# A change to a kernel

A Trainium2 kernel in raw Bass. Each change is traced through the code before it is run; then its result is given, and at the end why.

## The inputs

From the reference program:

~~~python
kernel_name = 'mk_conv_seq_d1_conv_nchw128_b465c2'
~~~

The reference program's inputs, by name, type and shape:

~~~text
x: float32 [32, 128, 28, 28]
L0_conv_conv_w: float32 [8, 128, 128, 3, 3]
L0_conv_conv_b: float32 [8, 128]
L0_conv_ih_w1: float32 [32, 128]
L0_conv_ih_b1: float32 [32]
L0_conv_ih_w2: float32 [384, 32]
L0_conv_ih_b2: float32 [384]
L0_conv_hh_w1: float32 [32, 128]
L0_conv_hh_b1: float32 [32]
L0_conv_hh_w2: float32 [384, 32]
L0_conv_hh_b2: float32 [384]
~~~

## The kernel

This version passes the check below. Parts that the changes do not touch are left out, as marked.

~~~python
import concourse.bass as bass
from concourse import mybir
from contextlib import ExitStack
B, C, H, W, L, R = 32, 128, 28, 28, 8, 32
PIX = H * W
HALF = W // 2
ROW = W + 2
STAGES = 4
ITERS = B + STAGES - 1
# ... lines 10 to 33 stand in the diff
        if task.looped:
            total = total + (task.i - LOOP_FROM) * sum(weight(t) for t in tasks_of(LOOP_FROM))
        else:
# ... lines 37 to 46 stand in the diff
def attending(task):
    return before(task, lambda t: int(t.layer > 0))
def made_before(task, own):
    return 1 + before(task, lambda t: own(t) + int(starts_image(t))) + int(starts_image(task))
# ... lines 51 to 95 stand in the diff
    table, count, per_loop, loop_base = {}, 0, 0, 0
# ... lines 97 to 105 stand in the diff
            per_loop = count - loop_base
    return table, loop_base, per_loop
PASSES, LOOP_BASE, PER_LOOP = pass_table()
def pass_number(kind, task):
    if not task.looped:
        return PASSES[kind, task.i, task.half, task.stage]
# ... lines 112 to 118 stand in the diff
    with ExitStack() as ctx:
        def sb(name, shape, dt=f32):
            return ctx.enter_context(nc.sbuf_tensor(name, shape, dt))
        def ps(name):
# ... lines 123 to 140 stand in the diff
        scratch = hist_all[:, sum(KEEP[:4]):sum(KEEP)].rearrange("p s n -> p (s n)")
        at = 0
        gathered = scratch[:, at:at + TERMS * 128].rearrange("p (t o) -> p t o", t=TERMS)
        middle, outer, half_middle = (scratch[:, at + (TERMS + k) * 128:at + (TERMS + k + 1) * 128] for k in range(3))
        at += (TERMS + 3) * 128
# ... lines 146 to 150 left out
        relu_out = sb("relu_out", [128, 2, H, W])
        x_in = sb("x_in", [128, PIX])
        x_out = sb("x_out", [128, PIX])
        state = sb("state", [128, STAGES, 3, L])
        pix_sum = sb("pix_sum", [128, 2, 1])
        query = sb("query", [128, 2, 1])
        products = sb("products", [128, 2, L])
        neg_max = sb("neg_max", [128, 2, 1])
        weights = sb("weights", [128, 2, L])
        weight_sum = sb("weight_sum", [128, 2, 1])
        inv_sum = sb("inv_sum", [128, 2, 1])
        factors = sb("factors", [128, 2, L])
        pooled_terms = sb("pooled_terms", [128, 2, L])
        pooled = sb("pooled", [128, 2, 1])
# ... lines 165 to 179 left out
        SEQ = 15
        conv_ps = [ps("conv_ps0"), ps("conv_ps1"), ps("conv_ps2")]
        prep_ps = conv_ps[2]
        side_ps = ps("side_ps")
        score_ps = side_ps[:, 0, 0:L]
# ... lines 185 to 194 left out
        w_lo_done = sem("w_lo_done")
# ... lines 196 to 201 left out
        pair_taken = sem("pair_taken")
# ... lines 203 to 205 left out
        w_gathered = sem("w_gathered")
        w_formed = sem("w_formed")
        prep_link = sem("prep_link")
        relu_done = sem("relu_done")
        query_ready = sem("query_ready")
        products_ready = sem("products_ready")
        scores_ready = sem("scores_ready")
        max_ready = sem("max_ready")
        exp_ready = sem("exp_ready")
        pooled_ready = sem("pooled_ready")
        attended = sem("attended")
        state_ready = sem("state_ready")
        link = sem("link")
# ... lines 219 to 224 left out
        pass_done = sem("pass_done")
# ... lines 226 to 230 left out
        out_stored = sem("out_stored")
        block = ctx.enter_context(nc.Block())
        def lane(task):
            return (task.i - task.stage) % STAGES
# ... lines 235 to 241 stand in the diff
        def parities(ap):
# ... lines 243 to 253 stand in the diff
            return feeding(Task(i - 1, 1, 0)) - 1 if not isinstance(i, int) or i else 0
        def image_terms(i):
            return forming(Task(i - 1, 1, 0)) - 1 if not isinstance(i, int) or i else 0
        def last_reader(stage, i, half):
            if half:
# ... lines 259 to 262 left out
        def wait_buffer_free(eng, stage, i, half):
# ... lines 264 to 267 left out
        def _(sp):
# ... lines 269 to 285 left out
            def iteration(i):
                if not isinstance(i, int) or i + 1 < B:
                    sp.wait_ge(operand_ready, image_operand(i) + 1)
                    sp.dma_start(x_in[:, :], x[i + 1].rearrange("c h w -> c (h w)")).then_inc(x_loaded, 16)
                if isinstance(i, int) and i < STAGES - 1:
                    for l in (2 * i + 2, 2 * i + 3):
                        sp.wait_ge(w_transposed, 3 * (l - 1))
                        sp.dma_start(w_raw[:, l % 2, :], conv_w[l].rearrange("o i a b -> o (i a b)")).then_inc(
                            w_loaded[l % 2], 16)
                if not isinstance(i, int) or i >= STAGES - 1:
                    sp.wait_ge(attended, attending(Task(i, 1, STAGES - 1)) + 1)
                    sp.dma_start(out[i - (STAGES - 1)].rearrange("c h w -> c (h w)"), x_out[:, :]).then_inc(
                        out_stored, 16)
# ... lines 299 to 304 left out
            sp.wait_ge(out_stored, 16 * B)
        @block.tensor
        def _(pe):
            pe.wait_ge(ident_set, 2)
            pe.wait_ge(consts_loaded, 16 * 9)
            nc.tensor.transpose(side_ps[:, 0, 2 * R:2 * R + L], conv_bias_raw, identity[0:L, 0:L])
            nc.tensor.transpose(side_ps[:, 0, 0:2 * R], w1_raw, identity[0:2 * R, 0:2 * R]).then_inc(
                setup_transposed, 1)
# ... lines 313 to 322 stand in the diff
                    if n >= 2:
                        pe.wait_ge(w_lo_done, n - 1)
                    for k in range(3):
                        last = nc.tensor.transpose(prep_ps[:, n % 2, k * 128:(k + 1) * 128], raw[:, 3 * r + k, :],
# ... lines 327 to 339 stand in the diff
                    pe.wait_ge(pair_taken, before(u, pairwise) + 1)
                else:
                    pe.wait_ge(sums_ready, before(u, pairwise) + 1)
            def conv(t, first, end):
                if first == end:
                    return
                l, at = t.layer, 0
                hi, lo = op_hi[t.stage], op_lo[t.stage]
                if first == 0:
                    pe.wait_ge(operand_ready, number(t) + 1)
# ... lines 350 to 379 left out
            def scores(t):
                n = attending(t)
                pe.wait_ge(products_ready, n + 1)
                if t.looped or n >= 1:
                    pe.wait_ge(exp_ready, n)
                nc.tensor.matmul(score_ps[:, 0:t.layer], score_ones[:, :], products[:, two(t), 0:t.layer],
                                 start=True, stop=True).then_inc(scores_ready, 1)
            def gate_first(kind, t):
                d, l = pass_number(kind, t), t.layer
                apart(pe, t)
                if kind == "seq":
# ... lines 391 to 397 stand in the diff
                    pe.wait_ge(gates_tanh, d)
                nc.tensor.matmul(hid_ps[0:R, cols], w1[:, 0:R], rhs, start=True, stop=True).then_inc(hid_mm, 1)
            def gate_second(kind, t):
                d, l = pass_number(kind, t), t.layer
                m = l if kind == "seq" else l + 1
                cols = slice(SEQ, SEQ + 1) if kind == "seq" else slice(0, 2 * l)
                pe.wait_ge(hid_relu, d + 1)
                for g in range(GATES):
                    mm = nc.tensor.matmul(gate_ps[:, g, cols], w2[:, g * 128:(g + 1) * 128], hidden[:, m, cols],
                                          start=True, stop=True)
                mm.then_inc(gates_mm, 1)
            def hidden_state(m):
# ... lines 410 to 452 stand in the diff
            nc.scalar.activation(w1[:, :], side_ps[:, 0, 0:2 * R], ACT.Copy).then_inc(setup_copied, 1)
            nc.scalar.activation(conv_bias[:, :], side_ps[:, 0, 2 * R:2 * R + L], ACT.Copy).then_inc(setup_copied, 1)
# ... lines 455 to 459 left out
            def prepare(l):
                for r in range(3):
# ... lines 462 to 468 stand in the diff
                        nc.scalar.activation(gathered[:, 3, :], taps[:, 0, :], ACT.Copy)
                        nc.scalar.activation(middle, taps[:, 1, :], ACT.Copy).then_inc(w_gathered, 1)
                        act.wait_ge(w_formed, n + 1)
                        nc.scalar.activation(w_hi[l][:, r:3 * TERMS:3, :], gathered, ACT.Copy).then_inc(w_hi_done, 1)
                    else:
                        nc.scalar.activation(w_hi[l][:, 3 * r:3 * r + 3, :], taps, ACT.Copy).then_inc(w_hi_done, 1)
            def hidden_state(m):
# ... lines 476 to 492 stand in the diff
                act.wait_ge(max_ready, attending(t) + 1)
                nc.scalar.activation(weights[:, two(t), 0:t.layer], score_ps[:, 0:t.layer], ACT.Exp,
                                     bias=neg_max[:, two(t), :],
                                     accum_out=weight_sum[:, two(t), :]).then_inc(exp_ready, 1)
            def edges(src_odd, src_even):
                nc.scalar.activation(terms[:, 3, :, 0:1], src_odd, ACT.Copy, scale=-1.0)
                nc.scalar.activation(terms[:, 2, :, HALF - 1:HALF], src_even, ACT.Copy, scale=-1.0).then_inc(
                    edges_ready, 1)
            def split_terms(k, stage, i, half):
                act.wait_ge(edges_ready, k + 1)
                act.wait_ge(terms_ready, k + 1)
                wait_buffer_free(act, stage, i, half)
                nc.scalar.activation(op_hi[stage][:, :, :, :], terms[:, :, :, :], ACT.Copy).then_inc(hi_ready, 1)
            def split_image(i):
                n = image_operand(i)
                act.wait_ge(x_loaded, 16 * i + 16)
                if not isinstance(i, int) or i:
                    act.wait_ge(operand_ready, n)
                rows = x_in[:, :].rearrange("p (h w) -> p h w", h=H)
                edges(rows[:, :, 1:2], rows[:, :, W - 2:W - 1])
                split_terms(image_terms(i), 0, i, 0)
            def split(t):
                n, stage = own_operand(t)
                apart(act, t)
                if t.layer:
                    act.wait_ge(attended, attending(t) + 1)
                else:
                    act.wait_ge(relu_done, number(t) + 1)
# ... lines 521 to 527 stand in the diff
                else:
                    wait_buffer_free(act, stage, i, half)
                    nc.scalar.activation(op_hi[stage][:, :, 1:W + 1], src, ACT.Copy).then_inc(hi_ready, 1)
            def take_m1(t):
                act.wait_ge(first_pair_done, before(t, pairwise) + 1)
                nc.scalar.activation(m1[:, :], conv_ps[banks_of(t)[0]][:, 0, 0:H * HALF], ACT.Copy).then_inc(
                    m1_ready, 1)
            def relu(t):
                n = number(t)
                if t.layer == 0:
# ... lines 538 to 593 stand in the diff
            nc.vector.memset(hidden[2 * R:KW, :, :], 1.0).then_inc(consts_set, 1)
            dve.wait_ge(consts_loaded, 16 * 9)
            nc.vector.tensor_scalar(w2[2 * R:KW, 0:256], w2[2 * R:KW, 0:256], 0.5, None, ALU.mult).then_inc(
                consts_set, 1)
# ... lines 598 to 604 stand in the diff
                        dve.wait_ge(prep_link, n + 1)
                        nc.vector.scalar_tensor_tensor(gathered[:, 0, :], outer, 0.5, half_middle,
                                                       ALU.mult, ALU.add)
                        nc.vector.scalar_tensor_tensor(gathered[:, 1, :], outer, 0.5, half_middle,
                                                       ALU.mult, ALU.subtract).then_inc(w_formed, 1)
                        src, rows = gathered, slice(r, 3 * TERMS, 3)
                    else:
                        src = prep_ps[:, n % 2, 0:384].rearrange("p (k o) -> p k o", k=3)
                        rows = slice(3 * r, 3 * r + 3)
                    dve.wait_ge(w_hi_done, n + 1)
                    nc.vector.tensor_tensor(w_lo[l][:, rows, :], src, w_hi[l][:, rows, :].bitcast(f32),
                                            ALU.subtract).then_inc(w_lo_done, 1)
            def form(n, odd, even):
                if not isinstance(n, int) or n:
                    dve.wait_ge(operand_ready, n)
                nc.vector.tensor_tensor(terms[:, 0], even, odd, ALU.add)
                nc.vector.tensor_tensor(terms[:, 1], odd, even, ALU.subtract)
                nc.vector.tensor_tensor(terms[:, 2, :, 0:HALF - 1], even[:, :, 1:HALF], even[:, :, 0:HALF - 1],
                                        ALU.subtract)
                nc.vector.tensor_tensor(terms[:, 3, :, 1:HALF], odd[:, :, 0:HALF - 1], odd[:, :, 1:HALF],
                                        ALU.subtract).then_inc(terms_ready, 1)
            def form_image(i):
                dve.wait_ge(x_loaded, 16 * i + 16)
                rows = x_in[:, :].rearrange("p (h w) -> p h w", h=H)
                form(image_operand(i), rows[:, :, 1:W:2], rows[:, :, 0:W:2])
            def rest_terms(n, stage):
                dve.wait_ge(hi_ready, n + 1)
                nc.vector.tensor_tensor(op_lo[stage][:, :, :, :], terms[:, :, :, :],
                                        op_hi[stage][:, :, :, :].bitcast(f32),
                                        ALU.subtract).then_inc(operand_ready, 1)
            def rest(t):
# ... lines 636 to 642 stand in the diff
                nc.vector.tensor_tensor(op_lo[stage][:, :, 1:W + 1], hist[t.layer][:, slot_of(t, t.layer)],
                                        op_hi[stage][:, :, 1:W + 1].bitcast(f32), ALU.subtract).then_inc(
# ... lines 645 to 736 stand in the diff
            pool.wait_ge(ident_set, 1)
            nc.gpsimd.affine_select(out=identity[:, :], in_=identity[:, :], compare_op=ALU.not_equal, fill=1.0,
# ... lines 739 to 742 left out
            def gate_pass(kind, t):
                d, l = pass_number(kind, t), t.layer
                m = l if kind == "seq" else l + 1
                cols = slice(SEQ, SEQ + 1) if kind == "seq" else slice(0, 2 * l)
                pool.wait_ge(gates_tanh, d + 1)
                nc.gpsimd.tensor_tensor(take[:, cols], gate_t[:, 0, cols], gate_t[:, 2, cols], ALU.mult).then_inc(
# ... lines 749 to 768 left out
                else:
                    mine = state[:, lane(t)]
                    nc.gpsimd.tensor_tensor(mine[:, 0:2, 0:l], mine[:, 0:2, 0:l],
                                            factor[:, cols].rearrange("p (a n) -> p a n", a=2), ALU.mult)
                    nc.gpsimd.tensor_tensor(mine[:, 2, 0:l], mine[:, 2, 0:l], factor[:, l:2 * l],
                                            ALU.mult).then_inc(pass_done, 1)
            def append(t):
                n, l, b = number(t), t.layer, two(t)
                mine = state[:, lane(t)]
                apart(pool, t)
                pool.wait_ge(query_ready, n + 1)
                nc.gpsimd.tensor_copy(mine[:, 0, l:l + 1], query[:, b, :])
                nc.gpsimd.tensor_copy(mine[:, 2, l:l + 1], ones16[:, 0:1])
                if l:
                    apart(pool, t)
                    pool.wait_ge(pooled_ready, attending(t) + 1)
                    nc.gpsimd.tensor_tensor(mine[:, 1, l:l + 1], pooled[:, b, :], query[:, b, :],
# ... lines 786 to 804 stand in the diff
    import numpy as np
    import concourse.bacc as bacc
# ... lines 807 to 810 left out
    for name in INPUTS:
        a = np.ascontiguousarray(inputs[name])
        arrays["in_" + name] = a
        args.append(nc.dram_tensor("in_" + name, a.shape, mb.dt.from_np(a.dtype), kind="ExternalInput").ap())
    args.append(nc.dram_tensor("out_0", (B, C, H, W), mb.dt.float32, kind="ExternalOutput").ap())
    conv_seq_kernel(nc, *args)
    return run(nc, [arrays], core_ids=[0]).results[0]["out_0"]
~~~

## The check

Each version is built for the chip and then run in the instruction-level simulator with its race detector on. The run must end, and the outputs must be finite and agree with the reference within bounds. A version can fail by a data race, a semaphore race, a deadlock, NaN or inf, wrong values, a read of memory that it has not written, or a refusal by the build. The simulator fills memory that was never written with NaN and refuses most reads of bytes that still belong to an earlier tile.

## Change 1, to the kernel above

~~~diff
--- before.py
+++ after.py
@@ -10,24 +10,28 @@
 LOOP_FROM, LOOP_TO = STAGES + 1, B - 1
 TAPS = 9
 TERMS = 4
-WINOGRAD = STAGES // 2 * 2
+PAIRWISE = (0, 2)
 GATES = 3
 KW = 2 * R + 2
-KEEP = [STAGES - t // 2 for t in range(L - 1)]
+KEEP = [STAGES + 1 - min(t, 1) - t // 2 for t in range(L - 1)]
+CUTS_DIRECT, CUTS_PAIRS = (3, 15, 48), (3, 15, 33)
+SLOTS = 2 * STAGES
 class Task:
     def __init__(self, i, half, stage):
         self.i, self.half, self.stage = i, half, stage
         self.layer = 2 * stage + half
         self.looped = not isinstance(i, int)
         self.gate_image = not self.looped and i == stage
-def stages_of(i):
-    if not isinstance(i, int):
-        return list(range(STAGES))
-    return [s for s in range(STAGES) if 0 <= i - s < B]
+        self.exists = self.looped or 0 <= i - stage < B
+    def back(self, k):
+        place = STAGES * self.half + self.stage - k
+        return Task(self.i + place // SLOTS, place % SLOTS // STAGES, place % STAGES)
+def slots_of(i):
+    return [Task(i, half, stage) for half in range(2) for stage in range(STAGES)]
 def tasks_of(i):
-    return [Task(i, half, s) for half in range(2) for s in stages_of(i)]
-def same_task(a, b):
-    return a.half == b.half and a.stage == b.stage
+    return [t for t in slots_of(i) if t.exists]
+def existing(task):
+    return task if task.exists and (task.looped or 0 <= task.i < ITERS) else None
 def before(task, weight):
     if task.looped or task.i >= LOOP_FROM:
         total = sum(weight(t) for i in range(LOOP_FROM) for t in tasks_of(i))
@@ -37,10 +41,11 @@
             total += sum(weight(t) for i in range(LOOP_FROM, task.i) for t in tasks_of(i))
     else:
         total = sum(weight(t) for i in range(task.i) for t in tasks_of(i))
-    for t in tasks_of(task.i):
-        if same_task(t, task):
+    for t in slots_of(task.i):
+        if t.half == task.half and t.stage == task.stage:
             break
-        total = total + weight(t)
+        if t.exists:
+            total = total + weight(t)
     return total
 def number(task):
     return before(task, lambda t: 1)
@@ -51,45 +56,30 @@
 def feeding(task):
     return made_before(task, lambda t: int(t.layer < L - 1))
 def forming(task):
-    return made_before(task, lambda t: int(t.layer + 1 < WINOGRAD))
+    return made_before(task, lambda t: int(feeds_pairs(t)))
 def starts_image(task):
     if task.half == 0 or (not task.looped and task.i + 1 >= B):
         return False
     return task.stage == 0
-def following(task):
-    mine = tasks_of(task.i)
-    at = [same_task(t, task) for t in mine].index(True)
-    if at + 1 < len(mine):
-        return mine[at + 1]
-    if not task.looped and task.i + 1 >= ITERS:
-        return None
-    return tasks_of(task.i + 1)[0]
-def preceding(task):
-    mine = tasks_of(task.i)
-    at = [same_task(t, task) for t in mine].index(True)
-    if at:
-        return mine[at - 1]
-    if not task.looped and task.i == 0:
-        return None
-    return tasks_of(task.i - 1)[-1]
-def prepared_in(task):
-    if task is None or task.looped or task.i >= STAGES - 1 or task.half == 0 or task.stage != stages_of(task.i)[0]:
+def prepared_in(slot):
+    if slot.looped or slot.i >= STAGES - 1:
         return ()
-    return 2 * task.i + 2, 2 * task.i + 3
+    if slot.stage == STAGES - 1:
+        return (2 * slot.i + 2 + slot.half,)
+    return (1,) if (slot.i, slot.half, slot.stage) == (0, 0, 1) else ()
 def pairwise(task):
-    return int(task.layer < WINOGRAD)
+    return int(task.stage in PAIRWISE)
+def feeds_pairs(task):
+    return task.layer < L - 1 and (task.layer + 1) // 2 in PAIRWISE
 def banks_of(task):
-    return ((0, 1), (2, 0), (1,), (2,))[task.stage]
-def adjacent(a, b):
-    return a is not None and b is not None and not a.looped and not b.looped and a.i - a.stage == b.i - b.stage
+    return (0, 1) if pairwise(task) else (2,)
 def own_passes(prev):
     if prev is None or not prev.gate_image:
         return []
     return [("seq", prev)] + ([("upd", prev)] if prev.layer else [])
-def ahead_pass(cur, prev, nxt):
-    if adjacent(prev, cur) and not cur.gate_image:
-        return "upd", cur
-    if cur is not None and nxt is not None and nxt.layer and not nxt.gate_image and not adjacent(cur, nxt):
+def ahead_pass(slot):
+    nxt = existing(slot.back(-1))
+    if nxt is not None and nxt.layer and not nxt.gate_image:
         return "upd", nxt
     return None
 def pass_table():
@@ -97,9 +87,9 @@
     for i in range(ITERS):
         if i == LOOP_FROM:
             loop_base = count
-        for t in tasks_of(i):
-            ahead = ahead_pass(t, preceding(t), following(t))
-            for kind, of in own_passes(preceding(t)) + ([ahead] if ahead else []):
+        for slot in slots_of(i):
+            ahead = ahead_pass(slot)
+            for kind, of in own_passes(existing(slot.back(1))) + ([ahead] if ahead else []):
                 table[kind, of.i, of.half, of.stage] = count
                 count += 1
         if i == LOOP_FROM:
@@ -112,7 +102,7 @@
     first = PASSES[kind, LOOP_FROM, task.half, task.stage]
     return first + (task.i - LOOP_FROM) * PER_LOOP
 def dve_links(t):
-    return 1 + t.layer if t.layer else 0
+    return 2 * t.layer
 def conv_seq_kernel(nc, x, conv_w, conv_b, ih_w1, ih_b1, ih_w2, ih_b2, hh_w1, hh_b1, hh_w2, hh_b2, out):
     f32, f32r = mybir.dt.float32, mybir.dt.float32r
     ALU, ACT, AX = mybir.AluOpType, mybir.ActivationFunctionType, mybir.AxisListType
@@ -123,18 +113,17 @@
             return ctx.enter_context(nc.psum_tensor(name, [128, 2, 512], f32))
         def sem(name):
             return ctx.enter_context(nc.semaphore(name))
-        sets = [3 * TERMS if l < WINOGRAD else TAPS for l in range(L)]
+        sets = [3 * TERMS if l // 2 in PAIRWISE else TAPS for l in range(L)]
         w_hi = [sb(f"w_hi{l}", [128, sets[l], 128], f32r) for l in range(L)]
         w_lo = [sb(f"w_lo{l}", [128, sets[l], 128], f32r) for l in range(L)]
         identity = sb("identity", [128, 128])
         conv_bias = sb("conv_bias", [128, L])
-        op_hi = [sb(f"op_hi{b}", [128, TERMS, H, HALF] if 2 * b < WINOGRAD else [128, H, ROW], f32r)
+        op_hi = [sb(f"op_hi{b}", [128, TERMS, H, HALF] if b in PAIRWISE else [128, H, ROW], f32r)
                  for b in range(STAGES)]
-        op_lo = [sb(f"op_lo{b}", [128, TERMS, H, HALF] if 2 * b < WINOGRAD else [128, H, ROW], f32r)
+        op_lo = [sb(f"op_lo{b}", [128, TERMS, H, HALF] if b in PAIRWISE else [128, H, ROW], f32r)
                  for b in range(STAGES)]
         terms = sb("terms", [128, TERMS, H, HALF])
         m1 = sb("m1", [128, H * HALF])
-        sums = sb("sums", [128, 2, H * HALF])
         hist_all = sb("hist_all", [128, sum(KEEP), PIX])
         hist = [hist_all[:, sum(KEEP[:t]):sum(KEEP[:t + 1])].rearrange("p s (h w) -> p s h w", h=H)
                 for t in range(L - 1)]
@@ -235,7 +224,7 @@
         def slot_of(task, t):
             return (task.i - task.stage) % KEEP[t] if KEEP[t] > 1 else 0
         def two(task):
-            return (task.stage if task.looped else number(task)) % 2
+            return task.stage % 2
         def apart(eng, task):
             if task.looped:
                 eng.wait_ge(consts_loaded, 16 * 9)
@@ -243,11 +232,16 @@
             return ap.rearrange("p h (q j) -> p q h j", q=2)
         def walk(body, eng):
             for i in range(LOOP_FROM):
-                body(i)
+                for slot in slots_of(i):
+                    body(slot)
             with eng.Fori(LOOP_FROM, LOOP_TO) as i:
-                body(i)
+                for slot in slots_of(i):
+                    body(slot)
             for i in range(LOOP_TO, ITERS):
-                body(i)
+                for slot in slots_of(i):
+                    body(slot)
+            for slot in slots_of(ITERS)[:3]:
+                body(slot)
         def own_operand(t):
             return feeding(t), (t.layer + 1) // 2
         def image_operand(i):
@@ -313,10 +307,10 @@
             for g in range(GATES):
                 last = nc.tensor.transpose(side_ps[0:2 * R, 1, g * 128:(g + 1) * 128], w2_raw[:, g, :], identity[:, :])
             last.then_inc(setup_transposed, 1)
-            def prepare(l, prev):
+            def prepare(l, slot):
                 pe.wait_ge(w_loaded[l % 2], 16 * (l // 2 + 1))
-                if prev is not None:
-                    pe.wait_ge(relu_done, number(prev) + 1)
+                if slot is not None and number(slot):
+                    pe.wait_ge(relu_done, number(slot))
                 raw = w_raw[:, l % 2, :].rearrange("o (i k) -> o k i", k=TAPS)
                 for r in range(3):
                     n = 3 * l + r
@@ -327,13 +321,13 @@
                                                    identity[:, :])
                     last.then_inc(w_transposed, 1)
             def wait_bank_free(t, part):
-                pair, u = banks_of(t)[part], preceding(t)
+                pair, u = banks_of(t)[part], t.back(1)
                 if pair == 2 and not t.looped and t.i < STAGES:
-                    pe.wait_ge(w_lo_done, 3 * min(L, 2 * (t.i + 1 + t.half)))
-                while u is not None and pair not in banks_of(u):
-                    u = preceding(u)
-                if u is None:
-                    return
+                    pe.wait_ge(w_lo_done, 3 * min(L, 2 * t.i + 2 + t.half))
+                while pair not in banks_of(u) or not u.exists:
+                    if not u.looped and u.i < 0:
+                        return
+                    u = u.back(1)
                 if not pairwise(u):
                     pe.wait_ge(relu_done, number(u) + 1)
                 elif banks_of(u).index(pair) == 0:
@@ -391,7 +385,7 @@
                     pe.wait_ge(query_ready, number(t) + 1)
                     cols, rhs = slice(SEQ, SEQ + 1), query[:, two(t), :]
                 else:
-                    before_it = Task(t.i if t.half else t.i - 1, 1 - t.half, t.stage if t.half else t.stage - 1)
+                    before_it = t.back(STAGES) if t.half else t.back(STAGES + 1)
                     pe.wait_ge(state_ready, number(before_it) + 1)
                     cols, rhs = slice(0, 2 * l), state[:, lane(t), 0:2, 0:l]
                 if t.looped or d >= 1:
@@ -410,43 +404,42 @@
                 pe.wait_ge(h_ready, m + 1)
                 nc.tensor.matmul(hid_ps[0:2 * R, :], w1[:, :], h_wide[:, :], start=True, stop=True).then_inc(hh_mm, 1)
                 pe.wait_ge(hh_relu, m + 1)
-            def slot(cur, prev, nxt):
-                alone = cur is None or adjacent(prev, cur) or (not cur.looped and cur.i == 1 and cur.half == 0
-                                                               and cur.stage == 0)
-                end = 0 if cur is None else 9 * TERMS if pairwise(cur) else 6 * TAPS
-                cut1, cut2 = (0, 0) if alone else (24, 32) if pairwise(cur) else (22, 40)
-                if not alone:
-                    conv(cur, 0, cut1)
-                for kind, t in own_passes(prev):
+            def step(slot):
+                cur, prev = existing(slot), existing(slot.back(1))
+                own, ahead = own_passes(prev), ahead_pass(slot)
+                if cur is not None:
+                    end = 9 * TERMS if pairwise(cur) else 6 * TAPS
+                    cuts = CUTS_PAIRS if pairwise(cur) else CUTS_DIRECT
+                    if not slot.looped and slot.i < STAGES:
+                        pe.wait_ge(w_lo_done, 3 * (cur.layer + 1))
+                    conv(cur, 0, cuts[0])
+                if ahead and not own:
+                    gate_first(*ahead)
+                if cur is not None:
+                    conv(cur, cuts[0], cuts[1])
+                if ahead and not own:
+                    gate_second(*ahead)
+                if cur is not None:
+                    conv(cur, cuts[1], cuts[2])
+                for kind, t in own:
                     gate_first(kind, t)
                     gate_second(kind, t)
                     if kind == "seq":
                         hidden_state(t.layer + 1)
                 if prev is not None and prev.layer:
                     scores(prev)
-                ahead = ahead_pass(cur, prev, nxt)
-                if ahead:
+                if ahead and own:
                     gate_first(*ahead)
-                if not alone:
-                    conv(cur, cut1, cut2)
-                if ahead:
                     gate_second(*ahead)
                 if cur is not None:
-                    conv(cur, cut2, end)
+                    conv(cur, cuts[2], end)
+                for l in prepared_in(slot):
+                    prepare(l, slot)
             pe.wait_ge(setup_copied, 4)
             pe.wait_ge(consts_set, 6)
             hidden_state(0)
-            for l in (0, 1):
-                prepare(l, None)
-            def iteration(i):
-                if isinstance(i, int) and i < STAGES:
-                    pe.wait_ge(w_lo_done, 6 * (i + 1))
-                for t in tasks_of(i):
-                    for l in prepared_in(t):
-                        prepare(l, preceding(t))
-                    slot(t, preceding(t), following(t))
-            walk(iteration, pe)
-            slot(None, tasks_of(ITERS - 1)[-1], None)
+            prepare(0, None)
+            walk(step, pe)
         @block.scalar
         def _(act):
             act.wait_ge(setup_transposed, 1)
@@ -462,7 +455,7 @@
                     n = 3 * l + r
                     act.wait_ge(w_transposed, n + 1)
                     taps = prep_ps[:, n % 2, 0:384].rearrange("p (k o) -> p k o", k=3)
-                    if l < WINOGRAD:
+                    if l // 2 in PAIRWISE:
                         if n:
                             act.wait_ge(w_lo_done, n)
                         nc.scalar.activation(gathered[:, 2, :], taps[:, 2, :], ACT.Copy)
@@ -476,17 +469,22 @@
                 act.wait_ge(hh_mm, m + 1)
                 nc.scalar.activation(hidden[R:2 * R, m, :], hid_ps[R:2 * R, :], ACT.Relu,
                                      bias=b1[R:2 * R, :]).then_inc(hh_relu, 1)
-            def gate_pass(kind, t):
-                d, l = pass_number(kind, t), t.layer
-                m = l if kind == "seq" else l + 1
-                cols = slice(SEQ, SEQ + 1) if kind == "seq" else slice(0, 2 * l)
+            def cols_of(kind, t):
+                return slice(SEQ, SEQ + 1) if kind == "seq" else slice(0, 2 * t.layer)
+            def gate_hidden(kind, t):
+                d, cols = pass_number(kind, t), cols_of(kind, t)
+                m = t.layer if kind == "seq" else t.layer + 1
                 act.wait_ge(hid_mm, d + 1)
                 nc.scalar.activation(hidden[0:R, m, cols], hid_ps[0:R, cols], ACT.Relu,
                                      bias=b1[0:R, :]).then_inc(hid_relu, 1)
+            def gate_tanh(kind, t):
+                d, cols = pass_number(kind, t), cols_of(kind, t)
                 act.wait_ge(gates_mm, d + 1)
                 if t.looped or d >= 1:
                     act.wait_ge(pass_done, d)
                 nc.scalar.activation(gate_t[:, :, cols], gate_ps[:, :, cols], ACT.Tanh).then_inc(gates_tanh, 1)
+            def gate_cell(kind, t):
+                d, cols = pass_number(kind, t), cols_of(kind, t)
                 act.wait_ge(cell_ready, d + 1)
                 nc.scalar.activation(cell_t[:, cols], cell[:, cols], ACT.Tanh, scale=0.25).then_inc(cell_tanh, 1)
             def exponentials(t):
@@ -521,7 +519,7 @@
                 src = hist[t.layer][:, slot_of(t, t.layer) if not t.looped else
                                     (t.i - t.stage + 2 * KEEP[t.layer]) % KEEP[t.layer]]
                 i, half = (t.i, 1) if t.half == 0 else (t.i + 1, 0)
-                if t.layer + 1 < WINOGRAD:
+                if feeds_pairs(t):
                     act.wait_ge(operand_ready, n)
                     edges(src[:, :, 0:1], src[:, :, W - 1:W])
                     split_terms(forming(t), stage, i, half)
@@ -538,56 +536,59 @@
                     apart(act, t)
                 if pairwise(t):
                     act.wait_ge(sums_ready, before(t, pairwise) + 1)
-                    src = sums[:, :, :]
+                    src = parities(relu_out[:, two(t)])
                 else:
                     act.wait_ge(conv_done, n + 1)
-                    src = conv_ps[banks_of(t)[0]][:, :, 0:H * HALF]
-                if t.looped or n >= 2:
-                    act.wait_ge(query_ready, n - 1)
-                    act.wait_ge(attended, attending(preceding(t)))
-                if t.layer == 0 and (t.looped or t.i >= KEEP[0]):
-                    act.wait_ge(attended, attending(t))
+                    src = conv_ps[banks_of(t)[0]][:, :, 0:H * HALF].rearrange("p q (h j) -> p q h j", h=H)
+                if t.looped or number(t.back(1)):
+                    act.wait_ge(query_ready, number(t.back(1)))
+                if t.looped or attending(t.back(1)):
+                    act.wait_ge(attended, attending(t.back(1)))
                 dst = hist[0][:, slot_of(t, 0)] if t.layer == 0 else relu_out[:, two(t)]
-                nc.scalar.activation(parities(dst),
-                                     src.rearrange("p q (h j) -> p q h j", h=H),
-                                     ACT.Relu, bias=conv_bias[:, t.layer:t.layer + 1],
+                nc.scalar.activation(parities(dst), src, ACT.Relu, bias=conv_bias[:, t.layer:t.layer + 1],
                                      accum_out=pix_sum[:, two(t), :]).then_inc(relu_done, 1)
-            def slot(cur, prev, nxt):
-                for kind, t in own_passes(prev):
-                    gate_pass(kind, t)
+            def step(slot):
+                cur, prev, prev2, prev3 = (existing(slot.back(k)) for k in range(4))
+                own, ahead = own_passes(prev), ahead_pass(slot)
+                if ahead and not own:
+                    gate_hidden(*ahead)
+                if prev3 is not None:
+                    if starts_image(prev3):
+                        split_image(prev3.i + 1)
+                    if prev3.layer < L - 1:
+                        split(prev3)
+                if prev2 is not None and prev2.layer:
+                    exponentials(prev2)
+                if ahead and not own:
+                    gate_tanh(*ahead)
+                if prev is not None:
+                    relu(prev)
+                if ahead and not own:
+                    gate_cell(*ahead)
+                for kind, t in own:
+                    gate_hidden(kind, t)
+                    gate_tanh(kind, t)
+                    gate_cell(kind, t)
                     if kind == "seq":
                         hidden_state(t.layer + 1)
-                if prev is not None and prev.layer:
-                    exponentials(prev)
-                ahead = ahead_pass(cur, prev, nxt)
-                if ahead:
-                    gate_pass(*ahead)
-                if prev is not None:
-                    if starts_image(prev):
-                        split_image(prev.i + 1)
-                    if prev.layer < L - 1:
-                        split(prev)
-                if cur is not None:
-                    if pairwise(cur):
-                        take_m1(cur)
-                    relu(cur)
+                if ahead and own:
+                    gate_hidden(*ahead)
+                    gate_tanh(*ahead)
+                    gate_cell(*ahead)
+                if cur is not None and pairwise(cur):
+                    take_m1(cur)
+                for l in prepared_in(slot):
+                    prepare(l)
             act.wait_ge(consts_loaded, 16 * 9)
             act.wait_ge(consts_set, 6)
             hidden_state(0)
-            for l in (0, 1):
-                prepare(l)
+            prepare(0)
             split_image(0)
-            def iteration(i):
-                for t in tasks_of(i):
-                    for l in prepared_in(t):
-                        prepare(l)
-                    slot(t, preceding(t), following(t))
-            walk(iteration, act)
-            slot(None, tasks_of(ITERS - 1)[-1], None)
+            walk(step, act)
         @block.vector
         def _(dve):
             nc.vector.memset(score_ones[:, :], float(C) ** -0.5).then_inc(consts_set, 1)
-            for b in range(WINOGRAD // 2, STAGES):
+            for b in sorted(set(range(STAGES)) - set(PAIRWISE)):
                 for op in (op_hi[b], op_lo[b]):
                     last = nc.vector.memset(op[:, :, 0:ROW:ROW - 1].bitcast(f32), 0.0)
             last.then_inc(consts_set, 1)
@@ -598,7 +599,7 @@
             def prepare(l):
                 for r in range(3):
                     n = 3 * l + r
-                    if l < WINOGRAD:
+                    if l // 2 in PAIRWISE:
                         dve.wait_ge(w_gathered, n + 1)
                         nc.vector.tensor_tensor(outer, gathered[:, 2, :], gathered[:, 3, :], ALU.add)
                         nc.vector.tensor_scalar(half_middle, middle, 0.5, None, ALU.mult).then_inc(prep_link, 1)
@@ -636,7 +637,7 @@
                 if t.layer == L - 1:
                     return
                 n, stage = own_operand(t)
-                if t.layer + 1 < WINOGRAD:
+                if feeds_pairs(t):
                     rest_terms(n, stage)
                     return
                 dve.wait_ge(hi_ready, n + 1)
@@ -645,92 +646,105 @@
                     operand_ready, 1)
             def gather(t):
                 w, (first, second) = before(t, pairwise), banks_of(t)
+                sums = parities(relu_out[:, two(t)])
+                if t.looped or attending(t.back(1)):
+                    dve.wait_ge(attended, attending(t.back(1)))
                 dve.wait_ge(m1_ready, w + 1)
-                m2 = conv_ps[first][:, 1, 0:H * HALF]
-                nc.vector.tensor_tensor(sums[:, 0, :], m1[:, :], m2, ALU.subtract)
-                nc.vector.tensor_tensor(sums[:, 1, :], m1[:, :], m2, ALU.add).then_inc(pair_taken, 1)
+                m1_rows, m2_rows = (ap.rearrange("p (h j) -> p h j", h=H)
+                                    for ap in (m1[:, :], conv_ps[first][:, 1, 0:H * HALF]))
+                nc.vector.tensor_tensor(sums[:, 0], m1_rows, m2_rows, ALU.subtract)
+                nc.vector.tensor_tensor(sums[:, 1], m1_rows, m2_rows, ALU.add).then_inc(pair_taken, 1)
                 dve.wait_ge(pair_taken, w + 1)
                 dve.wait_ge(conv_done, number(t) + 1)
-                nc.vector.tensor_tensor(sums[:, :, :], sums[:, :, :], conv_ps[second][:, :, 0:H * HALF],
+                nc.vector.tensor_tensor(sums, sums,
+                                        conv_ps[second][:, :, 0:H * HALF].rearrange("p q (h j) -> p q h j", h=H),
                                         ALU.add).then_inc(sums_ready, 1)
-            def deferred(t):
-                return t is not None and (t.looped or STAGES - 1 <= t.i < B) and t.layer < L - 1
-            def post(t, prev):
-                n, l, b = number(t), t.layer, two(t)
-                links = before(t, dve_links)
-                if pairwise(t):
-                    gather(t)
-                    if deferred(prev):
-                        rest(prev)
-                for layer in prepared_in(following(t)):
-                    prepare(layer)
+            def make_query(t):
+                n, b = number(t), two(t)
                 dve.wait_ge(relu_done, n + 1)
-                if t.looped or n >= 2:
-                    dve.wait_ge(state_ready, n - 1)
+                if t.looped or number(t.back(1)):
+                    dve.wait_ge(state_ready, number(t.back(1)))
                 nc.vector.tensor_scalar(query[:, b, :], pix_sum[:, b, :], 1.0 / PIX, None, ALU.mult).then_inc(
                     query_ready, 1)
-                if l:
-                    a = attending(t)
-                    dve.wait_ge(query_ready, n + 1)
-                    dve.wait_ge(pass_done, pass_number("upd", t) + 1)
-                    nc.vector.tensor_scalar(products[:, b, 0:l], state[:, lane(t), 0, 0:l], query[:, b, :], None,
-                                            ALU.mult).then_inc(products_ready, 1)
-                if deferred(prev) and not pairwise(t):
-                    rest(prev)
-                if starts_image(t):
-                    form_image(t.i + 1)
-                if l:
-                    dve.wait_ge(scores_ready, a + 1)
-                    nc.vector.tensor_reduce(neg_max[:, b, :], score_ps[:, 0:l], AX.X, ALU.max,
-                                            negate=True).then_inc(max_ready, 1)
-                    dve.wait_ge(exp_ready, a + 1)
-                    nc.vector.reciprocal(inv_sum[:, b, :], weight_sum[:, b, :]).then_inc(link, 1)
-                    dve.wait_ge(link, links + 1)
-                    nc.vector.scalar_tensor_tensor(factors[:, b, 0:l], weights[:, b, 0:l], inv_sum[:, b, :],
-                                                   state[:, lane(t), 2, 0:l], ALU.mult, ALU.mult).then_inc(link, 1)
-                    nc.vector.scalar_tensor_tensor(pooled_terms[:, b, 0:l], weights[:, b, 0:l], inv_sum[:, b, :],
-                                                   state[:, lane(t), 1, 0:l], ALU.mult, ALU.mult,
-                                                   accum_out=pooled[:, b, :]).then_inc(pooled_ready, 1)
-                    dve.wait_ge(link, links + 2)
-                    rows = "p h w -> p (h w)"
-                    acc = relu_out[:, b].rearrange(rows) if l == L - 1 else hist[l][:, slot_of(t, l)].rearrange(rows)
-                    src = relu_out[:, b].rearrange(rows)
-                    for u in range(l if l < L - 1 else l - 1):
+            def multiply_keys(t):
+                n, b = number(t), two(t)
+                dve.wait_ge(query_ready, n + 1)
+                dve.wait_ge(pass_done, pass_number("upd", t) + 1)
+                nc.vector.tensor_scalar(products[:, b, 0:t.layer], state[:, lane(t), 0, 0:t.layer], query[:, b, :],
+                                        None, ALU.mult).then_inc(products_ready, 1)
+            def maximum(t):
+                b = two(t)
+                dve.wait_ge(scores_ready, attending(t) + 1)
+                nc.vector.tensor_reduce(neg_max[:, b, :], score_ps[:, 0:t.layer], AX.X, ALU.max,
+                                        negate=True).then_inc(max_ready, 1)
+            def invert_sum(t):
+                b = two(t)
+                dve.wait_ge(exp_ready, attending(t) + 1)
+                nc.vector.reciprocal(inv_sum[:, b, :], weight_sum[:, b, :]).then_inc(link, 1)
+            def make_factors(t):
+                l, b = t.layer, two(t)
+                dve.wait_ge(link, before(t, dve_links) + 1)
+                nc.vector.scalar_tensor_tensor(factors[:, b, 0:l], weights[:, b, 0:l], inv_sum[:, b, :],
+                                               state[:, lane(t), 2, 0:l], ALU.mult, ALU.mult).then_inc(link, 1)
+                nc.vector.scalar_tensor_tensor(pooled_terms[:, b, 0:l], weights[:, b, 0:l], inv_sum[:, b, :],
+                                               state[:, lane(t), 1, 0:l], ALU.mult, ALU.mult,
+                                               accum_out=pooled[:, b, :]).then_inc(pooled_ready, 1)
+            def attend(t):
+                l, b, links = t.layer, two(t), before(t, dve_links)
+                dve.wait_ge(link, links + 2)
+                for u in range(l):
+                    for q in range(2):
+                        part = slice(q * HALF, (q + 1) * HALF)
+                        acc = relu_out[:, b, :, part] if l == L - 1 else hist[l][:, slot_of(t, l), :, part]
+                        dst = acc
+                        if u:
+                            dve.wait_ge(link, links + 1 + 2 * u + q)
+                        if l == L - 1 and u == l - 1:
+                            if q == 0 and (t.looped or t.i >= STAGES):
+                                dve.wait_ge(out_stored, 16 * (t.i - STAGES + 1))
+                            dst = x_out[:, 1 - q:PIX:2].rearrange("p (h j) -> p h j", h=H)
                         ins = nc.vector.scalar_tensor_tensor(
-                            acc, hist[u][:, slot_of(t, u)].rearrange(rows), factors[:, b, u:u + 1],
-                            src if u == 0 else acc, ALU.mult, ALU.add)
+                            dst, hist[u][:, slot_of(t, u), :, part], factors[:, b, u:u + 1],
+                            relu_out[:, b, :, part] if u == 0 else acc, ALU.mult, ALU.add)
                         if u < l - 1:
                             ins.then_inc(link, 1)
-                            dve.wait_ge(link, links + 3 + u)
-                        else:
+                        elif q:
                             ins.then_inc(attended, 1)
-                    if l == L - 1:
-                        if t.looped or t.i >= STAGES:
-                            dve.wait_ge(out_stored, 16 * (t.i - STAGES + 1))
-                        for q in range(2):
-                            part = slice(q * HALF, (q + 1) * HALF)
-                            ins = nc.vector.scalar_tensor_tensor(
-                                x_out[:, 1 - q:PIX:2].rearrange("p (h j) -> p h j", h=H),
-                                hist[l - 1][:, slot_of(t, l - 1), :, part], factors[:, b, l - 1:l],
-                                relu_out[:, b, :, part], ALU.mult, ALU.add)
-                        ins.then_inc(attended, 1)
-                if starts_image(t):
-                    rest_terms(image_operand(t.i + 1), 0)
-                if l + 1 < WINOGRAD:
-                    if l:
-                        dve.wait_ge(attended, attending(t) + 1)
-                    out_rows = hist[l][:, slot_of(t, l)]
-                    form(own_operand(t)[0], out_rows[:, :, 0:HALF], out_rows[:, :, HALF:W])
-                if not deferred(t):
-                    rest(t)
-            for l in (0, 1):
-                prepare(l)
+            def step(slot):
+                prev, prev2, prev3 = (existing(slot.back(k)) for k in range(1, 4))
+                attends = prev2 is not None and prev2.layer > 0
+                if attends:
+                    maximum(prev2)
+                if prev is not None and pairwise(prev):
+                    gather(prev)
+                if attends:
+                    invert_sum(prev2)
+                if prev3 is not None:
+                    if starts_image(prev3):
+                        rest_terms(image_operand(prev3.i + 1), 0)
+                    rest(prev3)
+                if attends:
+                    make_factors(prev2)
+                if prev is not None:
+                    make_query(prev)
+                    if prev.layer:
+                        multiply_keys(prev)
+                if attends:
+                    attend(prev2)
+                if prev2 is not None:
+                    if starts_image(prev2):
+                        form_image(prev2.i + 1)
+                    if feeds_pairs(prev2):
+                        if attends:
+                            dve.wait_ge(attended, attending(prev2) + 1)
+                        out_rows = hist[prev2.layer][:, slot_of(prev2, prev2.layer)]
+                        form(own_operand(prev2)[0], out_rows[:, :, 0:HALF], out_rows[:, :, HALF:W])
+                for l in prepared_in(slot):
+                    prepare(l)
+            prepare(0)
             form_image(0)
             rest_terms(0, 0)
-            def iteration(i):
-                for t in tasks_of(i):
-                    post(t, preceding(t))
-            walk(iteration, dve)
+            walk(step, dve)
         @block.gpsimd
         def _(pool):
             nc.gpsimd.memset(identity[:, :], 0.0).then_inc(ident_set, 1)
@@ -786,19 +800,15 @@
                                             ALU.add).then_inc(state_ready, 1)
                 else:
                     nc.gpsimd.tensor_copy(mine[:, 1, l:l + 1], query[:, b, :]).then_inc(state_ready, 1)
-            def slot(cur, prev, nxt):
-                for kind, t in own_passes(prev):
+            def step(slot):
+                for kind, t in own_passes(existing(slot.back(1))):
                     gate_pass(kind, t)
-                if prev is not None:
-                    append(prev)
-                ahead = ahead_pass(cur, prev, nxt)
+                ahead = ahead_pass(slot)
                 if ahead:
                     gate_pass(*ahead)
-            def iteration(i):
-                for t in tasks_of(i):
-                    slot(t, preceding(t), following(t))
-            walk(iteration, pool)
-            slot(None, tasks_of(ITERS - 1)[-1], None)
+                if existing(slot.back(2)) is not None:
+                    append(slot.back(2))
+            walk(step, pool)
 INPUTS = ["x", "L0_conv_conv_w", "L0_conv_conv_b", "L0_conv_ih_w1", "L0_conv_ih_b1", "L0_conv_ih_w2",
           "L0_conv_ih_b2", "L0_conv_hh_w1", "L0_conv_hh_b1", "L0_conv_hh_w2", "L0_conv_hh_b2"]
 def kernel(**inputs):
~~~

### Trace

1. Hunks in order.
 - Constants: `WINOGRAD` (layers 0 to 3) becomes `PAIRWISE = (0, 2)`. `KEEP` changes. `back`, `slots_of` and `existing` replace the neighbour helpers.
 - `before` now walks slots. `forming`, `prepared_in`, `banks_of` and `ahead_pass` are rewritten, as is the pass table.
 - `dve_links` becomes `2 * t.layer`.
 - `sets`, `op_hi` and `op_lo` follow `PAIRWISE`. `sums` is dropped.
 - `two` becomes stage parity. `walk` visits every slot plus three tail slots.
 - PE: `prepare`, `wait_bank_free`, `gate_first`, and `step` with cuts.
 - ACT: the `prepare` test, the split gate functions, `relu` reading sums from `relu_out`, and `step` with lags up to 3.
 - DVE: memset set, the `prepare` test, `gather` into `relu_out`, `attend` by halves, `step`.
 - Pool: `append` at lag 2.

2. Space. The old `KEEP` is 4,4,3,3,2,2,1 = 19. The new one is 5,4,3,3,2,2,1 = 20. The growth is 784 × 4 = 3136 B, and `sums` returned 2 × 392 × 4 = 3136 B. The pairwise layers are still four and the pairwise operand stages still two, so the total is unchanged. `scratch` still spans five slots (15 to 20).

3. Counts over slots. Does `number(t.back(1))` behave where slots are empty? For t=(0,1,0), `back(1)` is (0,0,3), and one existing task precedes it. The wait is therefore for everything up to two slots back. Stage parity alternates on every slot, so the last user of the buffer is covered. For (0,0,0), `back(1)` is (-1,1,3), and the sum over `range(-1)` is 0. In the loop, i-1 at i=5 means iteration 4, which already has eight tasks, so the linear extension is right.

4. Pass table. Iteration 4 first holds the own passes of (3,1,3), then seven "upd" passes. Iteration 5 holds seven. `PASSES[5] - 7` equals `PASSES[4]` for every task, so a looped task with index 4 reads correctly.

5. `hist[0]` reuse. Image m's layer 0 is written by `relu` in slot (m,0,1). With five slots the old contents are image m-5, last read by the attend of (m-2,1,3). `relu` waits for `attending(t.back(1))`, which includes that task. The added slot is what makes this hold, because image m-4 is still being read then.

6. `link`. For layer l the increments are reciprocal 1, factors 1, and 2(l-1) from the first l-1 rounds, giving 2l as in `dve_links`. For u=1, q=0 the wait is links+3, met by the increment of u=0, q=0. It is consistent.

7. `gather` into `relu_out`. The previous reader at that parity is two slots back. `dve.wait_ge(attended, attending(t.back(1)))` covers a layer above 0. For layer 0, `make_query` has already waited on its `relu_done`. No overlap is left.

8. Bank pair 2 and `prep_ps`. Preparations run at (0,0,1) for layer 1 and at (i,half,3), i<3, for layer 2i+2+half. None of those slots has an existing task of its own, and PE waits `relu_done >= number(slot)` first. A direct conv waits for 3·min(8, 2i+2+half) on `w_lo_done`; at (1,0,1) that is 12, the four layers prepared so far. Closed.

9. Which weight sets go through the Winograd preparation? `prepared_in` gives layers 1 at (0,0,1), 2 at (0,0,3), 3 at (0,1,3), 4 at (1,0,3), 5 at (1,1,3). With `l // 2 in PAIRWISE` the pairwise ones are 0, 1, 4 and 5; before they were 0, 1, 2 and 3. Do the semaphores of this branch survive the gap? The lines are:
 - ACT: `nc.scalar.activation(middle, taps[:, 1, :], ACT.Copy).then_inc(w_gathered, 1)`, then `act.wait_ge(w_formed, n + 1)`.
 - DVE: `dve.wait_ge(w_gathered, n + 1)`, an increment of `prep_link`, `dve.wait_ge(prep_link, n + 1)`, and an increment of `w_formed`.
 - Both sides use `n = 3 * l + r`.

10. Numbers by hand.
 - l=0: n=0,1,2; counts 1,2,3; waits 1,2,3.
 - l=1: n=3,4,5; counts reach 6; waits reach 6.
 - l=2 and l=3 take the `else` branches. ACT increments only `w_hi_done`, and DVE sets `src = prep_ps[...]` and increments only `w_lo_done`. `w_gathered`, `prep_link` and `w_formed` stay at 6.
 - l=4, r=0: n=12. ACT increments `w_gathered` to 7, then waits for `w_formed >= 13`. DVE waits for `w_gathered >= 13`, and the value is 7.

11. Can anything else raise `w_gathered`? All printed increments lie in the pairwise branch. The branch bodies are fully visible in the context and diff. The old code had exactly n+1 increments per wait, with contiguous layers 0 to 3, so no second source was needed. DVE therefore stops in slot (1,0,3), and ACT stops in the same `prepare(4)` with `w_formed` at 6.

12. Is that slot reached? SP loads layer 4 after `w_transposed >= 9` (layers 0 to 2, done by (0,0,3)). Image 1's operand is completed in slot (0,1,3). PE can transpose layer 4, r=0 and r=1, since `w_lo_done` is 12; for r=2 (n=14) it needs 13 and also stops. Nothing breaks the wait, and the values do not depend on timing.

13. Could a fault come earlier? The slots up to (1,0,3) use direct weights 2 and 3, whose `w_hi_done` and `w_lo_done` count on every layer. Appends at lag 2 need `pooled_ready` from `make_factors` in the same slot, and that precedes `make_query` on DVE. The scratch for layer 4 is not yet overlaid: `hist[4]` is first written at slot (2,1,0). No earlier race appears in the printed lines.

14. Weighing. The three preparation counters disagree with n+1 from layer 4 on, on every schedule. The forecast is a hang: ACT and DVE wait for 13 while the counters stand at 6 and 7, and PE and SP wait behind them.

Verdict before the run: it deadlocks (chance of passing: 3 in 100).

### Result

The version deadlocked.

~~~text
DeadlockException: Deadlock detected!
simulate(): machine quiescent with 36 timeline(s) still parked — deadlock:
  core 0 I-3817: parked on SemWait { wait: SyncWait { sync_type: semaphore, id: 121, ant_name: Some("w_formed"), wait_mode: sem_ge_imm, wait_value: Some(13), wait_reg: None }, receive_overhead_ns: 8 }
  core 0 I-442: parked on SemWait { wait: SyncWait { sync_type: semaphore, id: 109, ant_name: Some("w_lo_done"), wait_mode: sem_ge_imm, wait_value: Some(13), wait_reg: None }, receive_overhead_ns: 29 }
  core 0 I-5218: parked on SemWait { wait: SyncWait { sync_type: semaphore, id: 120, ant_name: Some("w_gathered"), wait_mode: sem_ge_imm, wait_value: Some(13), wait_reg: None }, receive_overhead_ns: 7 }
[cut]
~~~

## Trying a fix

Steps 10 and 11 found it: `w_formed` and `w_gathered` parked at 13 are the `n + 1` waits of layer 4, and `w_lo_done` 13 is PE behind them. The three waits, `prep_link` included, must count pairwise preparations only.

~~~diff
--- before.py
+++ after.py
@@ -70,4 +70,6 @@
 def pairwise(task):
     return int(task.stage in PAIRWISE)
+def pairwise_sets_before(l):
+    return 3 * sum(int(k // 2 in PAIRWISE) for k in range(l))
 def feeds_pairs(task):
     return task.layer < L - 1 and (task.layer + 1) // 2 in PAIRWISE
@@ -462,5 +464,5 @@
                         nc.scalar.activation(gathered[:, 3, :], taps[:, 0, :], ACT.Copy)
                         nc.scalar.activation(middle, taps[:, 1, :], ACT.Copy).then_inc(w_gathered, 1)
-                        act.wait_ge(w_formed, n + 1)
+                        act.wait_ge(w_formed, pairwise_sets_before(l) + r + 1)
                         nc.scalar.activation(w_hi[l][:, r:3 * TERMS:3, :], gathered, ACT.Copy).then_inc(w_hi_done, 1)
                     else:
@@ -601,8 +603,8 @@
                     n = 3 * l + r
                     if l // 2 in PAIRWISE:
-                        dve.wait_ge(w_gathered, n + 1)
+                        dve.wait_ge(w_gathered, pairwise_sets_before(l) + r + 1)
                         nc.vector.tensor_tensor(outer, gathered[:, 2, :], gathered[:, 3, :], ALU.add)
                         nc.vector.tensor_scalar(half_middle, middle, 0.5, None, ALU.mult).then_inc(prep_link, 1)
-                        dve.wait_ge(prep_link, n + 1)
+                        dve.wait_ge(prep_link, pairwise_sets_before(l) + r + 1)
                         nc.vector.scalar_tensor_tensor(gathered[:, 0, :], outer, 0.5, half_middle,
                                                        ALU.mult, ALU.add)
~~~

Layers 0 and 1 keep waits 1 to 6; layers 4 and 5 now wait for 7 to 12, exactly the increments made. `w_hi_done`, `w_lo_done` and `w_transposed` count every layer and keep `n`. `gathered` stays guarded by `w_lo_done`. No space is added. The remaining risk is what the hang hid: steady-state lags, buffer reuse and the left-out lines. The printed order of the later slots shows no further fault, so a pass is likelier than not. Chance of passing: 82 in 100.

The patched version passed the check.

The run confirms that layers 0, 1, 4 and 5 complete their preparation with waits 1 to 12, and that no second fault hid behind the stall in the simulator; the patched version was not run on a chip. The patch cures the fault: each replaced wait equals the increments made by then, so no order is added and no part of the change is given up. No other printed place needs mending.

## Why change 1 failed

A wait must not exceed the increments that can precede it. The rule comes from the code's counts, and the message confirms it.

Before the change, `l < WINOGRAD` sent layers 0 to 3 into the branch. No layer was skipped ahead of them, so n+1 equalled the number of increments, and that alone protected the three waits.

A chip would be harmed: the Trainium skill's "Debugging Trainium Hangs" names unsatisfiable semaphore waits as a cause of hangs. Not run there.

The trace in hindsight. The forecast was right, by the real cause. Steps 9 to 11 decided it, and step 12 gave PE's wait.

Step 13 is false in "the slots up to (1,0,3) use direct weights 2 and 3". Layer 3 belongs to task (1,1,1), which comes after (1,0,3). Of the direct layers only layer 2, at (1,0,1), is convolved before the stall. The forecast does not depend on it.

The passing result bears out the conclusions of steps 2 to 8 for the simulator, since the patched version alters only the three preparation waits. The trace named no second fault.

To carry over. When a change alters which layers take a branch, recount each semaphore raised only inside that branch against waits computed from the global layer index, starting at the first layer in the branch that comes after a skipped one.
